# A change to a kernel

A Trainium2 kernel in raw Bass. Each change is traced through the code before it is run; then its result is given, and at the end why.

## The inputs

The reference program's inputs, by name, type and shape:

~~~text
L0_attn_x: float32 [2, 2048, 256]
L0_attn_w_qkv: float32 [256, 768]
L0_attn_w_out: float32 [256, 256]
L0_attn_b_out: float32 [256]
L0_ffn_in_proj_w: float32 [768, 256]
L0_ffn_in_proj_b: float32 [768]
L0_ffn_out_proj_w: float32 [256, 256]
L0_ffn_out_proj_b: float32 [256]
L0_ffn_gate_w: float32 [8, 256]
L0_ffn_gate_b: float32 [8]
L0_ffn_expert_w: float32 [8, 256, 256]
L0_ffn_expert_b: float32 [8, 256]
L0_ffn_ln1_w: float32 [256]
L0_ffn_ln1_b: float32 [256]
L0_ffn_ln2_w: float32 [256]
L0_ffn_ln2_b: float32 [256]
~~~

## The kernel

This version passes the check below. Parts that the changes do not touch are left out, as marked.

~~~python
from contextlib import ExitStack
import functools
import numpy as np
import concourse.bass as bass
from concourse import mybir
F32 = mybir.dt.float32
BF16 = mybir.dt.bfloat16
U32 = mybir.dt.uint32
ALU = mybir.AluOpType
ACT = mybir.ActivationFunctionType
AX_X = mybir.AxisListType.X
P = 128
E = 256
EC = E // P
B, N = 2, 2048
H, DH = 16, 16
DV = DH + 1
TB = N // P
NT = B * TB
GT = 4
GQ = GT * P
GB = TB // GT
NG = B * GB
HJ = 4
NE = 8
SLOTS = 6
KR = SLOTS * DH
NPART = 3
EPARTS = (0, 1, 2, 0, 1, 0)
STACKS = ((0, 0, 3, 0), (0, 3, 1, 0), (0, 4, 2, 0), (1, 0, 2, 0), (1, 2, 3, 0), (1, 5, 1, 0))
KRING = GB
QRING = 2
VRUN = 2
PB = VRUN * HJ
NEG = -1.0e30
EPS = 1e-5
LEAD = GT
TAIL = NT - GT
ORDER = (0, 1, 2, 3, 4, 5, 6, 7)
HALVED = (0, 7)
LATE = [GT * s + u for s in ORDER for u in range(GT)]
JOBS = [(s, hg, j0, GT // (1 + (s in HALVED))) for s in ORDER for j0 in ((0, GT // 2) if s in HALVED else (0,))
        for hg in range(H // HJ)]
NJ = len(JOBS)
def place(J):
    return ORDER.index(JOBS[J][0])
def first_diag(J):
    return GT * (JOBS[J][0] % GB)
def key_tiles(J):
    s, hg, j0, nj = JOBS[J]
    return first_diag(J) + j0 + nj
def key_tiles_before(J):
    return sum(key_tiles(x) for x in range(J))
def key_tile_at(g):
    J = 0
    while g >= key_tiles(J):
        g -= key_tiles(J)
        J += 1
    return J, g
def keys_groups(J):
    return JOBS[J][0] % GB + 1
def heads_together(cols):
    return HJ if cols == P else HJ // 2 if cols == 2 * P else 1
@functools.lru_cache(None)
def mx_list(J):
    s, hg, j0, nj = JOBS[J]
    out = []
    for c in range(keys_groups(J)):
        for j in range(j0, j0 + nj):
            cols = (j + 1) * P if c == s % GB else GQ
            n = heads_together(cols)
            out += [(c, j, h, n, cols) for h in range(0, HJ, n)]
    return out
def st_tiles(J, kb):
    s, hg, j0, nj = JOBS[J]
    return max(j0, kb - first_diag(J)), j0 + nj
@functools.lru_cache(None)
def st_list(J):
    out = []
    for kb in range(key_tiles(J)):
        lo, hi = st_tiles(J, kb)
        n = heads_together((hi - lo) * P)
        out += [(kb, h, n, (hi - lo) * P) for h in range(0, HJ, n)]
    return out
def st_last(J, kb):
    return max(i for i, x in enumerate(st_list(J)) if x[0] <= kb)
def tiles_before(J):
    return sum(x[3] for x in JOBS[:J])
def pair_count(pair):
    return sum(1 for x in range(pair % 4, pair + 1, 4) if x * 2 // GT != GB)
def loads_before(J, c):
    return sum(1 for x in range(J) if key_tiles(x) > GT * c)
def last_job(place_, u=GT - 1):
    return max((J for J in range(NJ) if place(J) == place_ and JOBS[J][2] <= u < JOBS[J][2] + JOBS[J][3]), default=-1)
def early_set(T):
    return T if T < LEAD else 0
def early_prior(T):
    return -1 if T < LEAD else 0 if T == LEAD else T - 1
def early_count(T):
    return 1 if T < LEAD else T - LEAD + 2
def late_set(T):
    return max(T - TAIL, 0)
def late_prior(T):
    return T - 1 if T <= TAIL else -1
def late_count(T):
    return T + 1 if T <= TAIL else 1
def dense_count(T):
    return T - SPARSE + 1 if T <= TAIL else 1
BANKS = 7
SHARE = {"mx": 3, "st": 3, "stage": 4}
EMPTIES = {"w_m": "w_mc", "w_o": "w_oc", "a_xT": "a_xTc", "a_q": "a_qc", "a_s": "a_exp", "a_pT": "a_pTc", "a_y": "a_yc", "a_o": "a_res", "r_rT": "r_rTc",
# ... lines 112 to 114 left out
EMPTIED_FOR = {reader: filler for filler, reader in EMPTIES.items()}
KBYTES = {"load_x": 256, "load_qk": 512, "load_out": 256, "load_in": 768, "load_b0": 128, "load_b1": 128, "load_b2": 640,
# ... lines 117 to 119 left out
INDIRECT = {"s_g": 2200, "b_g1": 2200, "b_g2": 2200, "t_sc": 2200}
SETTLE = {"PE": 200, "ACT": 150, "DVE": 150, "POOL": 120, "SP": 1700}
SPARSE = 24
CHUNK = 8
CHUNKS = SPARSE // CHUNK
BLOCKS = 2 * CHUNK + NE - 1
def stage_steps():
    rows = {}
    def add(name, T, engine, ns, *before):
        turn = {"a": -1.0, "d": 5.0, "f": 6.0, "g": 7.0, "w": -2.0}.get(name[0], 0.0) - (name[:4] == "load")
        if name[0] not in "dfg":
            turn -= 5
        rows[name, T] = engine, ns, T + turn + sum(x[0][0] == name[0] and x[1] == T for x in rows) / 32, \
            [x for x in before if x[1] >= 0]
# ... lines 134 to 138 left out
    add("w_eb", 0, "DVE", 1200, ("load_moe", 0))
# ... lines 140 to 154 left out
    for T in range(NT):
# ... lines 156 to 199 left out
    for T in range(NT):
# ... lines 201 to 235 left out
        if T < SPARSE:
# ... lines 237 to 247 left out
            add("b_load", T, "SP", 450, ("f_st", T), ("h_aff2", T - 1))
            add("b_g1", T, "POOL", 1300, ("t_tab", c), ("s_st", u + BLOCKS - 1), ("b_load", T))
            add("b_g2", T, "POOL", 1300, ("b_g1", T))
# ... lines 251 to 254 left out
            if i == CHUNK - 1:
# ... lines 256 to 262 left out
                for x in range(BLOCKS):
                    add("s_w", u + x, "SP", 900, ("t_tab", c), ("s_e", u + x - 2), ("w_o", 0))
                    add("s_g", u + x, "POOL", 1300, ("t_id", c), ("f_st", last), ("s_T", u + x - 2))
                    add("s_T", u + x, "PE", 215, ("s_g", u + x), ("s_e", u + x - 1))
                    add("s_Tc", u + x, "ACT", 300, ("s_T", u + x), ("s_e", u + x - 2))
                    add("s_e", u + x, "PE", 900, ("s_Tc", u + x), ("s_w", u + x))
                    add("s_ec", u + x, "ACT", 300, ("s_e", u + x), ("s_st", u + x - 2))
# ... lines 270 to 272 left out
            add("h_load", T, "SP", 450, ("b_g2", T), ("st0", tile), ("h_store", T - 1))
            add("h_st", T, "DVE", 330, ("b_g2", T))
# ... lines 275 to 317 left out
    def add(name, J, engine, ns, rank, *before):
        rows[name, J] = engine, ns, rank, [x for x in before if x[1] >= 0]
    for J in range(NJ):
        (s, hg, j0, nj), nk, length = JOBS[J], key_tiles(J), turn[J + 1] - turn[J]
# ... lines 322 to 326 left out
        for i, (c, j, h, heads, cols) in enumerate(mx_list(J)):
# ... lines 328 to 340 left out
        for i, (kb, h, heads, cols) in enumerate(st_list(J)):
# ... lines 342 to 361 left out
def kind_of(step):
    return step[0] if step[0] in SHARE else "stage"
# ... lines 364 to 371 left out
    for step, (_, _, _, before) in rows.items():
        before = set(before)
# ... lines 374 to 392 left out
        for engine, steps in open_steps.items() if best is None else ():
# ... lines 394 to 404 left out
        engine, ns, _, _ = rows[step]
# ... lines 406 to 428 left out
def build(nc, windows, cs, w_qk_t, w_out, in_t, in_b, wo_t, gate_t, exp_t, exp_b, rows, gate_b, out):
    order, use = plan()
    x0_dram = nc.dram_tensor("x0_scratch", (NT * P, E), F32, kind="Internal").ap()
    v_dram = nc.dram_tensor("v_scratch", (NT * P, H * DV), F32, kind="Internal").ap()
    acc_dram = nc.dram_tensor("acc_scratch", (SPARSE * P, E), F32, kind="Internal").ap()
    x1_dram = [nc.dram_tensor(f"x1{c}_scratch", (CHUNK * P, E), F32, kind="Internal").ap() for c in range(CHUNKS)]
    ys_dram = [nc.dram_tensor(f"ys{c}_scratch", (BLOCKS * P, E), F32, kind="Internal").ap() for c in range(CHUNKS)]
    id_dram = [nc.dram_tensor(f"id{c}_scratch", (BLOCKS * P, 2), U32, kind="Internal").ap() for c in range(CHUNKS)]
    parts_dram = nc.dram_tensor("parts_scratch", (NT * NPART * 2 * E, P), BF16, kind="Internal").ap()
    with ExitStack() as ctx:
        def sb(name, shape, dt=F32):
            return ctx.enter_context(nc.sbuf_tensor(name, shape, dt))
        def sem(name):
            return ctx.enter_context(nc.semaphore(name))
        small = sb("small", [P, 358])
        small_taken = 0
        def narrow(width):
            nonlocal small_taken
            small_taken += width
            return small[:, small_taken - width:small_taken]
        def four(width):
            return [narrow(width) for _ in range(4)]
# ... lines 451 to 466 left out
        b_out, b_v, b_op, g1, b1, g2, b2 = (rowv[:, i, :] for i in range(7))
        gathering = sb("gathering", [P, 4096])
        room_taken = 0
        def lodge(width):
            nonlocal room_taken
            room_taken += width
            return gathering[:, room_taken - width:room_taken]
        wslot = [lodge(EC * E).rearrange("p (c d) -> p c d", c=EC) for _ in range(2)]
        xslot, yslot = [lodge(E) for _ in range(2)], [lodge(E) for _ in range(2)]
# ... lines 476 to 480 left out
        before = hotR_before[:, CHUNK * 2 * NE:].rearrange("p (i e) -> p i e", i=CHUNK)
# ... lines 482 to 487 left out
        placed, own, ids = lodge(2 * CHUNK).bitcast(U32), lodge(4 * CHUNK).bitcast(U32), lodge(2 * BLOCKS).bitcast(U32)
        own = own.rearrange("p (i k o) -> p i k o", i=CHUNK, k=2)
        tab_w = lodge(BLOCKS).bitcast(mybir.dt.int32)
        accB, x0B, stB, mvB, rstdB, veB = lodge(E), lodge(E), lodge(6), lodge(2), lodge(1), lodge(1)
# ... lines 492 to 494 left out
        qs = sb("qs", [P, H * QRING * GQ], BF16)
        ks = sb("ks", [P, H * KRING * GQ], BF16)
        qs5 = qs[:, :].rearrange("p (r j h t) -> p r j h t", r=QRING, j=GT, h=H)
        ks5 = ks[:, :].rearrange("p (r j h t) -> p r j h t", r=KRING, j=GT, h=H)
# ... lines 499 to 504 left out
        nmp = sb("nmp", [P, P], BF16)
        nmT = sb("nmT", [NPART * GT * HJ, P], BF16)
# ... lines 507 to 512 left out
        def carve(name, width):
            nonlocal taken
            taken += width
            return [sb(name, [P, width])[:, :]] + [x[:, taken - width:taken] for x in early_room]
# ... lines 517 to 542 left out
        def halves(x):
            return x.rearrange("p (c t) -> p c t", c=EC)
# ... lines 545 to 561 left out
        eb = acc[0][0:NE, :]
# ... lines 563 to 570 left out
        bank = [ctx.enter_context(nc.psum_tensor(f"bank{i}", [P, 512], F32)) for i in range(8)]
        obank = bank[BANKS]
        def ps(*step):
            return bank[use[step][0]]
        filled = [sem(f"filled{b}") for b in range(BANKS)]
        emptied = [sem(f"emptied{b}") for b in range(BANKS)]
        def fill(*step):
            b, n = use[step]
            return filled[b], n
        def drain(*step):
            b, n = use[step]
            return emptied[b], n
        qk_loaded, out_loaded, in_loaded = sem("qk_loaded"), sem("out_loaded"), sem("in_loaded")
        b0_loaded, b1_loaded, b2_loaded = sem("b0_loaded"), sem("b1_loaded"), sem("b2_loaded")
        moe_loaded, ones_loaded, ones_rest = sem("moe_loaded"), sem("ones_loaded"), sem("ones_rest")
        consts, rows_set, scaled = sem("consts"), sem("rows_set"), sem("scaled")
        nm_ready, part0_ready, rest_ready, part1_ready, nmp_ready = (
            sem(x) for x in ("nm_ready", "part0_ready", "rest_ready", "part1_ready", "nmp_ready"))
        nm_loaded = sem("nm_loaded")
# ... lines 590 to 600 left out
        PAIR = 2 * 3 * 16
# ... lines 602 to 607 left out
        def split(T):
            return (first_parts_ready, T + 1) if T < LEAD else (parts_ready, T - LEAD + 1)
# ... lines 610 to 623 left out
        eb_loaded, eb_step, ebp_loaded = sem("eb_loaded"), sem("eb_step"), sem("ebp_loaded")
        wp_step = sem("wp_step")
        lists_ready, dummy_stored = sem("lists_ready"), sem("dummy_stored")
        hot_ready, hot12_ready, hotsum_ready, dg_ready = (
            sem(x) for x in ("hot_ready", "hot12_ready", "hotsum_ready", "dg_ready"))
        tab_step, x1_stored, ids_stored, ids_loaded = (
            sem(x) for x in ("tab_step", "x1_stored", "ids_stored", "ids_loaded"))
        acc_stored = sem("acc_stored")
        wslot_loaded, xslot_loaded, yslot_stored = (
            [sem(f"{x}{i}") for i in range(2)] for x in ("wslot_loaded", "xslot_loaded", "yslot_stored"))
        acc_loaded, gathered, hotR_step = (sem(x) for x in ("acc_loaded", "gathered", "hotR_step"))
        back_dve, back_pool, back_out = (sem(x) for x in ("back_dve", "back_pool", "back_out"))
        LISTS, TABS = 6, 12
        CONSTS, MOE_LOADS = 15, 5
        block = ctx.enter_context(nc.Block())
        @block.sync
        def _(sp):
            def x0_in_dram(T):
                return x0_stored[early_set(T)], 16 * early_count(T)
            for step in order:
# ... lines 644 to 670 left out
                elif name == "load_moe":
                    for dst, src in ((wo[:, :, :], wo_t.rearrange("(c p) d -> p c d", p=P)),
                                     (gw[:, :, :], gate_t.rearrange("(c p) d -> p c d", p=P)),
                                     (gb_sb[:, :], gate_b)):
                        sp.dma_start(dst, src).then_inc(moe_loaded, 16)
                    sp.dma_start(eb, exp_b).then_inc(eb_loaded, 16)
                elif name == "load_ebp":
                    sp.wait_ge(consts, CONSTS)
                    sp.wait_ge(eb_step, 4)
                    for i, a in enumerate(EPARTS):
                        sp.dma_start(ebp[i * NE:(i + 1) * NE, :], eparts[:, a * E:(a + 1) * E]).then_inc(ebp_loaded, 16)
                elif name == "load_ew":
                    sp.wait_ge(*fill("w_o", 0))
# ... lines 684 to 686 left out
                elif name == "load_dummy":
                    sp.wait_ge(lists_ready, LISTS)
                    for x in id_dram:
                        sp.dma_start(x.rearrange("(p t) o -> p (t o)", p=P), ids).then_inc(dummy_stored, 16)
                elif name == "f_st":
                    sp.wait_ge(*drain("f_b", T))
                    sp.wait_ge(x1_ready, T + 1)
                    sp.dma_start(x1_dram[T // CHUNK][T % CHUNK * P:(T % CHUNK + 1) * P, :], x1[0]).then_inc(x1_stored, 16)
                    sp.dma_start(acc_dram[T * P:(T + 1) * P, :], rD[0]).then_inc(acc_stored, 16)
                elif name == "t_id":
                    sp.wait_ge(ids_stored, 16 * 2 * CHUNK * (T + 1))
# ... lines 698 to 710 left out
                elif name == "s_st":
                    u, t = T, T % BLOCKS
                    sp.wait_ge(*drain("s_e", u))
                    sp.dma_start(ys_dram[u // BLOCKS][t * P:(t + 1) * P, :], yslot[u % 2]).then_inc(yslot_stored[u % 2], 16)
                elif name == "b_load":
                    sp.wait_ge(acc_stored, 16 * (T + 1))
                    if T:
                        sp.wait_ge(back_dve, 7 * (T - 1) + 4)
                    sp.dma_start(accB, acc_dram[T * P:(T + 1) * P, :]).then_inc(acc_loaded, 16)
# ... lines 720 to 723 left out
                elif name == "ones_later":
# ... lines 725 to 728 left out
                    sp.dma_start(ones[:, GT:, :], ones[:, 0:1, :].broadcast_to([NPART, (KRING - 1) * GT, H * P]))\
                        .then_inc(ones_rest, 16)
# ... lines 731 to 763 left out
                elif name[:3] == "qst":
# ... lines 765 to 772 left out
                    sp.dma_start(qs5[slot * DH:(slot + n) * DH, T // GT % QRING, T % GT],
# ... lines 774 to 792 left out
                elif name == "nm_st":
                    J = T
                    s, hg, j0, nj = JOBS[J]
                    sp.wait_ge(*drain("nm_T", J))
                    for j in range(nj):
                        sp.dma_start(qs5[KR:KR + NPART, place(J) % QRING, j0 + j, hg * HJ:(hg + 1) * HJ, :],
                                     nmT[j * NPART * HJ:(j + 1) * NPART * HJ, :]).then_inc(nm_loaded, 16)
# ... lines 800 to 815 left out
                elif name == "h_load":
                    tile = LATE[T]
                    sp.wait_ge(*x0_in_dram(tile))
                    sp.wait_ge(gathered, 32 * (T + 1))
                    if T:
                        sp.wait_ge(back_out, 16 * T)
                    sp.dma_start(x0B, x0_dram[tile * P:(tile + 1) * P, :]).then_inc(acc_loaded, 16)
                elif name == "h_store":
                    sp.wait_ge(back_dve, 7 * T + 7)
                    sp.dma_start(out[LATE[T] * P:(LATE[T] + 1) * P, :], x0B).then_inc(back_out, 16)
                elif name == "g_store":
# ... lines 827 to 833 left out
            sp.wait_ge(back_out, 16 * SPARSE)
        @block.gpsimd
        def _(pool):
# ... lines 837 to 853 left out
            for step in order:
# ... lines 855 to 928 left out
                elif name == "t_sc":
                    pool.wait_ge(tab_step, TABS * (T + 1))
                    pool.wait_ge(dummy_stored, 16 * CHUNKS)
# ... lines 932 to 934 left out
                elif name == "s_g":
                    u, t = T, T % BLOCKS
                    pool.wait_ge(ids_loaded, 16 * (u // BLOCKS + 1))
                    pool.wait_ge(x1_stored, 16 * CHUNK * (u // BLOCKS + 1))
                    if u >= 2:
                        pool.wait_ge(*fill("s_T", u - 2))
                    pool.indirect_dma_start(xslot[u % 2], None, x1_dram[u // BLOCKS], bass.IndirectOffsetOnAxis(
                        ap=ids[:, 2 * t:2 * t + 1], axis=0)).then_inc(xslot_loaded[u % 2], 16)
                elif name in ("b_g1", "b_g2"):
                    k = int(name[3]) - 1
                    u = (T // CHUNK + 1) * BLOCKS - 1
                    if k == 0:
                        pool.wait_ge(tab_step, TABS * (T // CHUNK + 1))
                        pool.wait_ge(acc_loaded, 32 * T + 16)
                        for x in (u - 1, u):
                            pool.wait_ge(yslot_stored[x % 2], 16 * (x // 2 + 1))
                    else:
                        pool.wait_ge(gathered, 32 * T + 16)
                    pool.indirect_dma_start(accB, None, ys_dram[T // CHUNK], bass.IndirectOffsetOnAxis(
                        ap=placed[:, 2 * (T % CHUNK) + k:2 * (T % CHUNK) + k + 1], axis=0), compute_op=ALU.add)\
                        .then_inc(gathered, 16)
                elif name == "h_rstd2":
                    pool.wait_ge(back_dve, 7 * T + 2)
                    if T:
                        pool.wait_ge(back_pool, 5 * T)
# ... lines 960 to 962 left out
                elif name == "h_xb":
                    if T == 0:
                        pool.wait_ge(b2_loaded, 16)
                    pool.wait_ge(acc_loaded, 32 * T + 32)
                    pool.wait_ge(back_pool, 5 * T + 2)
                    pool.tensor_tensor(x0B, x0B, b2, ALU.add).then_inc(back_pool, 1)
                elif name == "h_rstd3":
                    pool.wait_ge(back_dve, 7 * T + 6)
                    pool.wait_ge(back_pool, 5 * T + 3)
                    pool.tensor_scalar(veB, mvB[:, 1:2], EPS, None, ALU.add).then_inc(back_pool, 1)
# ... lines 973 to 1006 left out
        def _(act):
            def copy(o, i, scale=1.0):
                return nc.scalar.activation(o, i, ACT.Copy, scale=scale)
            for step in order:
# ... lines 1011 to 1034 left out
                elif name == "nm_Tc":
                    J = T
                    act.wait_ge(*fill("nm_T", J))
                    if J:
                        act.wait_ge(nm_loaded, 16 * tiles_before(J))
# ... lines 1040 to 1042 left out
                elif name == "o_evac":
                    J = T
# ... lines 1045 to 1095 left out
                elif name == "s_ec":
                    u = T
                    act.wait_ge(*fill("s_e", u))
                    if u >= 2:
                        act.wait_ge(yslot_stored[u % 2], 16 * (u // 2))
                    t = u % BLOCKS
                    act.wait_ge(ids_loaded, 16 * (u // BLOCKS + 1))
                    copy(yslot[u % 2], bk[:, 0:E], ids[:, 2 * t + 1:2 * t + 2].bitcast(F32)).then_inc(emptied[b], 1)
                elif name in ("f_e1c", "f_e3c"):
                    k = int(name[3])
# ... lines 1106 to 1113 left out
        def _(dve):
            v = nc.vector
            for step in order:
# ... lines 1117 to 1141 left out
                elif name in ("nm_b", "nm_c", "nm_d", "nm_e"):
                    nj = JOBS[T][3]
                    whole, rest = (x[:, 0:nj * HJ].rearrange("p (j h) -> p j h", j=nj) for x in (nm, nmd))
                    part = [nmp[:, 0:nj * NPART * HJ].rearrange("p (j a h) -> p j a h", j=nj, a=NPART)[:, :, a, :]
# ... lines 1146 to 1326 left out
                    def spread(x, n):
                        return x.unsqueeze(1).broadcast_to([P, n, NE])
# ... lines 1329 to 1344 left out
                elif name == "w_eb":
                    part = [eparts[:, a * E:(a + 1) * E] for a in range(NPART)]
                    dve.wait_ge(eb_loaded, 16)
                    v.tensor_copy(part[0], eb).then_inc(eb_step, 1)
                    dve.wait_ge(eb_step, 1)
                    v.tensor_tensor(eb, eb, part[0], ALU.subtract).then_inc(eb_step, 1)
                    dve.wait_ge(eb_step, 2)
                    v.tensor_copy(part[1], eb).then_inc(eb_step, 1)
                    dve.wait_ge(eb_step, 3)
                    v.tensor_tensor(part[2], eb, part[1], ALU.subtract).then_inc(eb_step, 1)
# ... lines 1355 to 1396 left out
                elif name == "f_gt":
                    dve.wait_ge(top_ready, T + 1)
                    if T == 0:
                        dve.wait_ge(lists_ready, LISTS)
                    elif T % CHUNK == 0:
                        dve.wait_ge(ids_stored, 16 * 2 * T)
                    v.tensor_copy(own[:, T % CHUNK, :, 1].bitcast(F32), top8[:, 0:2]).then_inc(dg_ready, 1)
                elif name == "t_tab":
# ... lines 1405 to 1411 left out
                    if T:
                        dve.wait_ge(gathered, 32 * CHUNK * T)
                        dve.wait_ge(tab_step, n0)
                    v.tensor_scalar(tab_c, bk[:, 0:NE], 1.0 / P, None, ALU.mult).then_inc(emptied[b], 1)
                    dve.wait_ge(*drain("t_cnt", T))
                    v.tensor_tensor(G, tab_c.unsqueeze(2).broadcast_to(by_e), iota8.unsqueeze(1).broadcast_to(by_e),
# ... lines 1418 to 1445 left out
                elif name in ("f_e0c", "f_e2c"):
# ... lines 1447 to 1452 left out
                    v.scalar_tensor_tensor(out=acc[f], in0=bk[:, E:2 * E], scalar=wts[f][:, 2 * k + 1:2 * k + 2],
                                           in1=acc[f], op0=ALU.mult, op1=ALU.add).then_inc(emptied[b], 1)
                elif name == "h_st":
                    dve.wait_ge(gathered, 32 * (T + 1))
                    if T:
                        dve.wait_ge(back_dve, 7 * T)
                    v.bn_stats(stB, accB).then_inc(back_dve, 1)
                elif name == "h_mv":
                    dve.wait_ge(back_dve, 7 * T + 1)
                    v.bn_aggr(mvB, stB).then_inc(back_dve, 1)
                elif name == "h_norm2":
                    dve.wait_ge(back_dve, 7 * T + 2)
                    v.scalar_tensor_tensor(out=accB, in0=accB, scalar=mvB[:, 0:1], in1=g2, op0=ALU.subtract,
                                           op1=ALU.mult).then_inc(back_dve, 1)
                elif name == "h_aff2":
                    dve.wait_ge(back_dve, 7 * T + 3)
                    dve.wait_ge(back_pool, 5 * T + 3)
                    v.scalar_tensor_tensor(out=x0B, in0=accB, scalar=rstdB[:, 0:1], in1=x0B, op0=ALU.mult,
                                           op1=ALU.add).then_inc(back_dve, 1)
                elif name == "h_zst":
                    dve.wait_ge(back_dve, 7 * T + 4)
                    v.bn_stats(stB, x0B).then_inc(back_dve, 1)
                elif name == "h_zmv":
                    dve.wait_ge(back_dve, 7 * T + 5)
                    v.bn_aggr(mvB, stB).then_inc(back_dve, 1)
                elif name == "h_norm3":
                    dve.wait_ge(back_pool, 5 * T + 5)
                    v.tensor_scalar(x0B, x0B, mvB[:, 0:1], rstdB[:, 0:1], ALU.subtract, ALU.mult)\
                        .then_inc(back_dve, 1)
                elif name == "g_y":
                    dve.wait_ge(esum_ready, T - SPARSE + 1)
# ... lines 1484 to 1517 left out
        def _(pe):
# ... lines 1519 to 1521 left out
            for step in order:
# ... lines 1523 to 1529 left out
                if name == "mx":
# ... lines 1531 to 1548 left out
                    for x in range(heads):
                        head = hg * HJ + h + x
                        last = mm(bk[:, x * cols:(x + 1) * cols].rearrange("p (n t) -> p n t", t=P),
                                  qs5[0:KR, pos % QRING, j, head, :], ks5[0:KR, kslot, 0:cols // P, head, :],
# ... lines 1553 to 1560 left out
                elif name == "st":
# ... lines 1562 to 1566 left out
                    if J == i == 0:
                        pe.wait_ge(ones_loaded, 16)
                    if i == 0 and place(J) == 1 and hg == 0:
                        pe.wait_ge(ones_rest, 16)
                    if i == 0:
                        pe.wait_ge(nm_loaded, 16 * tiles_before(J + 1))
# ... lines 1573 to 1576 left out
                    for x in range(heads):
                        head = hg * HJ + h + x
                        last = mm(bk[:, x * cols:(x + 1) * cols].rearrange("p (n t) -> p n t", t=P),
                                  ks5[0:KR + NPART, kslot, kb % GT, head, :],
                                  qs5[0:KR + NPART, place(J) % QRING, lo:hi, head, :],
# ... lines 1582 to 1739 left out
def kernel(L0_attn_x, L0_attn_w_qkv, L0_attn_w_out, L0_attn_b_out, L0_ffn_in_proj_w, L0_ffn_in_proj_b,
# ... lines 1741 to 1775 left out
    args = [nc.dram_tensor(n, a.shape, mybir.dt.from_np(a.dtype), kind="ExternalInput").ap()
            for n, a in arrays.items()]
    args.append(nc.dram_tensor("out", (NT * P, E), F32, kind="ExternalOutput").ap())
# ... lines 1779 to 1782 left out
~~~

## The check

Each version is built for the chip and then run in the instruction-level simulator with its race detector on. The run must end, and the outputs must be finite and agree with the reference within bounds. A version can fail by a data race, a semaphore race, a deadlock, NaN or inf, wrong values, a read of memory that it has not written, or a refusal by the build. The simulator fills memory that was never written with NaN and refuses most reads of bytes that still belong to an earlier tile.

## Change 1, to the kernel above

~~~diff
--- before.py
+++ after.py
@@ -84,8 +84,6 @@
     return out
 def st_last(J, kb):
     return max(i for i, x in enumerate(st_list(J)) if x[0] <= kb)
-def tiles_before(J):
-    return sum(x[3] for x in JOBS[:J])
 def pair_count(pair):
     return sum(1 for x in range(pair % 4, pair + 1, 4) if x * 2 // GT != GB)
 def loads_before(J, c):
@@ -117,7 +115,7 @@
           "load_moe": 300, "load_ew": 2048, "st0": 128, "vstore": 136, "pst": 384, "d_load": 128, "g_load": 128,
           "g_store": 128, "f_st": 256, "t_id": 100, "s_w": 256, "s_st": 128, "b_load": 128, **{f"{'qk'[x[0]]}st{k % 3}": 64 * x[2] for k, x in enumerate(STACKS)},
           **{f"kh{hg}{k}": 16 * STACKS[3 + k][2] for k in range(3) for hg in range(H // HJ)}, **{f"vload{c}": 136 for c in range(GB)}}
-INDIRECT = {"s_g": 2200, "b_g1": 2200, "b_g2": 2200, "t_sc": 2200}
+INDIRECT = {"s_g": 3600, "b_g1": 4000, "b_g2": 5000, "t_sc": 3600}
 SETTLE = {"PE": 200, "ACT": 150, "DVE": 150, "POOL": 120, "SP": 1700}
 SPARSE = 24
 CHUNK = 8
@@ -136,7 +134,7 @@
         add(name, 0, "SP", 1600 if name == "load_moe" else 500,
             *[("kst2", GT - 1)] * (name in late_loads), *[("w_o", 0)] * (name == "load_ew"))
         rows[name, 0] = *rows[name, 0][:2], -6.99 + k / 8, rows[name, 0][3]
-    add("w_eb", 0, "DVE", 1200, ("load_moe", 0))
+    add("w_eb", 0, "DVE", 1200, ("load_moe", 0), ("load_ew", 0), ("w_scale", 0))
     add("load_ebp", 0, "SP", 2700, ("w_eb", 0))
     rows["w_eb", 0] = *rows["w_eb", 0][:2], -0.5, rows["w_eb", 0][3]
     rows["load_ebp", 0] = *rows["load_ebp", 0][:2], -0.5, rows["load_ebp", 0][3]
@@ -245,9 +243,9 @@
             add("f_st", T, "SP", 900, ("f_acc0", T))
             i = T % CHUNK
             last = c * CHUNK + CHUNK - 1
-            add("b_load", T, "SP", 450, ("f_st", T), ("h_aff2", T - 1))
-            add("b_g1", T, "POOL", 1300, ("t_tab", c), ("s_st", u + BLOCKS - 1), ("b_load", T))
-            add("b_g2", T, "POOL", 1300, ("b_g1", T))
+            add("b_load", T, "SP", 450, ("f_st", T), ("h_aff2", T - 2), ("s_st", u + BLOCKS - 1))
+            add("b_g1", T, "POOL", 1900, ("t_tab", c), ("s_st", u + BLOCKS - 1), ("b_load", T))
+            add("b_g2", T, "POOL", 1900, ("b_g1", T))
             back = c * CHUNK + CHUNK - 1 + 6 + 1.2 + (2.6 + 0.5 * i if c < CHUNKS - 1 else 1.3 + 0.25 * i)
             rows["b_load", T] = *rows["b_load", T][:2], back - 0.3, rows["b_load", T][3]
             rows["b_g1", T] = *rows["b_g1", T][:2], back - 0.2, rows["b_g1", T][3]
@@ -263,15 +261,15 @@
                 for x in range(BLOCKS):
                     add("s_w", u + x, "SP", 900, ("t_tab", c), ("s_e", u + x - 2), ("w_o", 0))
                     add("s_g", u + x, "POOL", 1300, ("t_id", c), ("f_st", last), ("s_T", u + x - 2))
-                    add("s_T", u + x, "PE", 215, ("s_g", u + x), ("s_e", u + x - 1))
+                    add("s_T", u + x, "PE", 215, ("s_g", u + x), ("s_Tc", u + x - 1))
                     add("s_Tc", u + x, "ACT", 300, ("s_T", u + x), ("s_e", u + x - 2))
                     add("s_e", u + x, "PE", 900, ("s_Tc", u + x), ("s_w", u + x))
-                    add("s_ec", u + x, "ACT", 300, ("s_e", u + x), ("s_st", u + x - 2))
+                    add("s_ec", u + x, "ACT", 300, ("s_e", u + x), ("s_st", u + x - 2), *[("h_store", c * CHUNK - 1)] * (x < 2))
                     add("s_st", u + x, "SP", 900, ("s_ec", u + x))
                     for k, name in enumerate(("s_w", "s_g", "s_T", "s_Tc", "s_e", "s_ec", "s_st")):
                         rows[name, u + x] = *rows[name, u + x][:2], base + 0.1 + (2.5 if c < CHUNKS - 1 else 1.2) * x / BLOCKS + k / 100, rows[name, u + x][3]
-            add("h_load", T, "SP", 450, ("b_g2", T), ("st0", tile), ("h_store", T - 1))
-            add("h_st", T, "DVE", 330, ("b_g2", T))
+            add("h_load", T, "SP", 450, ("st0", tile), ("h_store", T - 2), ("s_st", u + BLOCKS - 1))
+            add("h_st", T, "DVE", 330, ("b_g2", T), ("h_norm3", T - 1))
             add("h_mv", T, "DVE", 100, ("h_st", T))
             add("h_rstd2", T, "POOL", 950, ("h_mv", T))
             add("h_xb", T, "POOL", 700, ("h_load", T), ("h_rstd2", T))
@@ -488,13 +486,14 @@
         placed, own, ids = lodge(2 * CHUNK).bitcast(U32), lodge(4 * CHUNK).bitcast(U32), lodge(2 * BLOCKS).bitcast(U32)
         own = own.rearrange("p (i k o) -> p i k o", i=CHUNK, k=2)
         tab_w = lodge(BLOCKS).bitcast(mybir.dt.int32)
-        accB, x0B, stB, mvB, rstdB, veB = lodge(E), lodge(E), lodge(6), lodge(2), lodge(1), lodge(1)
+        accB, x0B = [lodge(E), yslot[0]], [lodge(E), yslot[1]]
+        stB, mvB, rstdB, veB = lodge(6), lodge(2), lodge(1), lodge(1)
         assert room_taken <= 4096
         wqkt = ew[:, 0, 0:2 * EC * E].rearrange("p (c d) -> p c d", c=2 * EC)
         woutn = ew[:, 1, 0:EC * E].rearrange("p (c d) -> p c d", c=EC)
         qs = sb("qs", [P, H * QRING * GQ], BF16)
         ks = sb("ks", [P, H * KRING * GQ], BF16)
-        qs5 = qs[:, :].rearrange("p (r j h t) -> p r j h t", r=QRING, j=GT, h=H)
+        qs6 = qs[:, :].rearrange("p (r g j h t) -> p r g j h t", r=QRING, g=H // HJ, j=GT, h=HJ)
         ks5 = ks[:, :].rearrange("p (r j h t) -> p r j h t", r=KRING, j=GT, h=H)
         ones = ks[KR:KR + NPART, :].rearrange("p (n c) -> p n c", n=KRING * GT)
         vcur = sb("vcur", [P, TB, HJ, DV])
@@ -582,7 +581,7 @@
             return emptied[b], n
         qk_loaded, out_loaded, in_loaded = sem("qk_loaded"), sem("out_loaded"), sem("in_loaded")
         b0_loaded, b1_loaded, b2_loaded = sem("b0_loaded"), sem("b1_loaded"), sem("b2_loaded")
-        moe_loaded, ones_loaded, ones_rest = sem("moe_loaded"), sem("ones_loaded"), sem("ones_rest")
+        moe_loaded, ones_loaded = sem("moe_loaded"), sem("ones_loaded")
         consts, rows_set, scaled = sem("consts"), sem("rows_set"), sem("scaled")
         nm_ready, part0_ready, rest_ready, part1_ready, nmp_ready = (
             sem(x) for x in ("nm_ready", "part0_ready", "rest_ready", "part1_ready", "nmp_ready"))
@@ -621,9 +620,9 @@
             sem(x) for x in ("x0fb_ready", "y_ready", "st2_ready", "mv2_ready", "ve2_ready", "rstd2_ready"))
         xh2_ready, z_ready, st3_ready, mv3_ready, ve3_ready, rstd3_ready, ob_ready = (
             sem(x) for x in ("xh2_ready", "z_ready", "st3_ready", "mv3_ready", "ve3_ready", "rstd3_ready", "ob_ready"))
-        eb_loaded, eb_step, ebp_loaded = sem("eb_loaded"), sem("eb_step"), sem("ebp_loaded")
+        ebp_loaded = sem("ebp_loaded")
         wp_step = sem("wp_step")
-        lists_ready, dummy_stored = sem("lists_ready"), sem("dummy_stored")
+        lists_ready = sem("lists_ready")
         hot_ready, hot12_ready, hotsum_ready, dg_ready = (
             sem(x) for x in ("hot_ready", "hot12_ready", "hotsum_ready", "dg_ready"))
         tab_step, x1_stored, ids_stored, ids_loaded = (
@@ -631,11 +630,17 @@
         acc_stored = sem("acc_stored")
         wslot_loaded, xslot_loaded, yslot_stored = (
             [sem(f"{x}{i}") for i in range(2)] for x in ("wslot_loaded", "xslot_loaded", "yslot_stored"))
-        acc_loaded, gathered, hotR_step = (sem(x) for x in ("acc_loaded", "gathered", "hotR_step"))
-        back_dve, back_pool, back_out = (sem(x) for x in ("back_dve", "back_pool", "back_out"))
+        hotR_step = sem("hotR_step")
+        acc_loaded, residual_loaded, gathered, back_out = (
+            [sem(f"{x}{i}") for i in range(2)] for x in ("acc_loaded", "residual_loaded", "gathered", "back_out"))
+        back_dve, back_pool = sem("back_dve"), sem("back_pool")
         LISTS, TABS = 6, 12
         CONSTS, MOE_LOADS = 15, 5
         block = ctx.enter_context(nc.Block())
+        def blocks_stored(engine, T):
+            last = (T // CHUNK + 1) * BLOCKS - 1
+            for x in (last - 1, last):
+                engine.wait_ge(yslot_stored[x % 2], 16 * (x // 2 + 1))
         @block.sync
         def _(sp):
             def x0_in_dram(T):
@@ -673,10 +678,10 @@
                                      (gw[:, :, :], gate_t.rearrange("(c p) d -> p c d", p=P)),
                                      (gb_sb[:, :], gate_b)):
                         sp.dma_start(dst, src).then_inc(moe_loaded, 16)
-                    sp.dma_start(eb, exp_b).then_inc(eb_loaded, 16)
+                    sp.dma_start(eb, exp_b).then_inc(moe_loaded, 16)
                 elif name == "load_ebp":
                     sp.wait_ge(consts, CONSTS)
-                    sp.wait_ge(eb_step, 4)
+                    sp.wait_ge(scaled, 2 + 4)
                     for i, a in enumerate(EPARTS):
                         sp.dma_start(ebp[i * NE:(i + 1) * NE, :], eparts[:, a * E:(a + 1) * E]).then_inc(ebp_loaded, 16)
                 elif name == "load_ew":
@@ -687,14 +692,14 @@
                 elif name == "load_dummy":
                     sp.wait_ge(lists_ready, LISTS)
                     for x in id_dram:
-                        sp.dma_start(x.rearrange("(p t) o -> p (t o)", p=P), ids).then_inc(dummy_stored, 16)
+                        sp.dma_start(x.rearrange("(p t) o -> p (t o)", p=P), ids).then_inc(ids_stored, 16)
                 elif name == "f_st":
                     sp.wait_ge(*drain("f_b", T))
                     sp.wait_ge(x1_ready, T + 1)
                     sp.dma_start(x1_dram[T // CHUNK][T % CHUNK * P:(T % CHUNK + 1) * P, :], x1[0]).then_inc(x1_stored, 16)
                     sp.dma_start(acc_dram[T * P:(T + 1) * P, :], rD[0]).then_inc(acc_stored, 16)
                 elif name == "t_id":
-                    sp.wait_ge(ids_stored, 16 * 2 * CHUNK * (T + 1))
+                    sp.wait_ge(ids_stored, 16 * (CHUNKS + 2 * CHUNK * (T + 1)))
                     if T:
                         for x in range(T * BLOCKS - 2, T * BLOCKS):
                             sp.wait_ge(xslot_loaded[x % 2], 16 * (x // 2 + 1))
@@ -714,9 +719,10 @@
                     sp.dma_start(ys_dram[u // BLOCKS][t * P:(t + 1) * P, :], yslot[u % 2]).then_inc(yslot_stored[u % 2], 16)
                 elif name == "b_load":
                     sp.wait_ge(acc_stored, 16 * (T + 1))
-                    if T:
-                        sp.wait_ge(back_dve, 7 * (T - 1) + 4)
-                    sp.dma_start(accB, acc_dram[T * P:(T + 1) * P, :]).then_inc(acc_loaded, 16)
+                    if T >= 2:
+                        sp.wait_ge(back_dve, 7 * (T - 2) + 4)
+                    blocks_stored(sp, T)
+                    sp.dma_start(accB[T % 2], acc_dram[T * P:(T + 1) * P, :]).then_inc(acc_loaded[T % 2], 16)
                 elif name == "ones":
                     sp.wait_ge(rows_set, 2)
                     sp.dma_start(ones[:, 1:GT, :], ones[:, 0:1, :].broadcast_to([NPART, GT - 1, H * P]))\
@@ -726,8 +732,9 @@
                         sp.wait_ge(*drain("r_v", x))
                         for stored in (x0_stored, parts_stored, v_stored):
                             sp.wait_ge(stored[x], 16)
+                    sp.wait_ge(ones_loaded, 16)
                     sp.dma_start(ones[:, GT:, :], ones[:, 0:1, :].broadcast_to([NPART, (KRING - 1) * GT, H * P]))\
-                        .then_inc(ones_rest, 16)
+                        .then_inc(ones_loaded, 16)
                 elif name == "st0":
                     sp.wait_ge(x0_ready, T + 1)
                     sp.dma_start(x0_dram[T * P:(T + 1) * P, :], x0[e]).then_inc(x0_stored[e], 16)
@@ -770,7 +777,7 @@
                     if pair >= 4:
                         sp.wait_ge(q_loaded[pair % 4], PAIR * (pair // 4))
                     r0 = tile * (NPART * 2 * E) + a * E
-                    sp.dma_start(qs5[slot * DH:(slot + n) * DH, T // GT % QRING, T % GT],
+                    sp.dma_start(qs6[slot * DH:(slot + n) * DH, T // GT % QRING, :, T % GT],
                                  parts_dram[r0:r0 + n * E, :].rearrange("(d h) t -> d h t", h=H))\
                         .then_inc(q_loaded[pair % 4], 16)
                 elif name[:5] == "vload":
@@ -794,9 +801,8 @@
                     J = T
                     s, hg, j0, nj = JOBS[J]
                     sp.wait_ge(*drain("nm_T", J))
-                    for j in range(nj):
-                        sp.dma_start(qs5[KR:KR + NPART, place(J) % QRING, j0 + j, hg * HJ:(hg + 1) * HJ, :],
-                                     nmT[j * NPART * HJ:(j + 1) * NPART * HJ, :]).then_inc(nm_loaded, 16)
+                    sp.dma_start(qs6[KR:KR + NPART, place(J) % QRING, hg, j0:j0 + nj].rearrange("a j h t -> a (j h t)"),
+                                 nmT[0:nj * NPART * HJ, :]).then_inc(nm_loaded, 16)
                 elif name in ("d_load", "g_load"):
                     tile = LATE[T]
                     sp.wait_ge(*x0_in_dram(tile))
@@ -816,13 +822,13 @@
                 elif name == "h_load":
                     tile = LATE[T]
                     sp.wait_ge(*x0_in_dram(tile))
-                    sp.wait_ge(gathered, 32 * (T + 1))
-                    if T:
-                        sp.wait_ge(back_out, 16 * T)
-                    sp.dma_start(x0B, x0_dram[tile * P:(tile + 1) * P, :]).then_inc(acc_loaded, 16)
+                    if T >= 2:
+                        sp.wait_ge(back_out[T % 2], 16 * (T // 2))
+                    blocks_stored(sp, T)
+                    sp.dma_start(x0B[T % 2], x0_dram[tile * P:(tile + 1) * P, :]).then_inc(residual_loaded[T % 2], 16)
                 elif name == "h_store":
                     sp.wait_ge(back_dve, 7 * T + 7)
-                    sp.dma_start(out[LATE[T] * P:(LATE[T] + 1) * P, :], x0B).then_inc(back_out, 16)
+                    sp.dma_start(out[LATE[T] * P:(LATE[T] + 1) * P, :], x0B[T % 2]).then_inc(back_out[T % 2], 16)
                 elif name == "g_store":
                     sp.wait_ge(ob_ready, T - SPARSE + 1)
                     sp.dma_start(out[LATE[T] * P:(LATE[T] + 1) * P, :], x0f[f]).then_inc(out_stored[f], 16)
@@ -831,7 +837,8 @@
                     sp.wait_ge(done[early_set(x)], 16 * early_count(x))
             for T in range(TAIL, NT):
                 sp.wait_ge(out_stored[late_set(T)], 16 * dense_count(T))
-            sp.wait_ge(back_out, 16 * SPARSE)
+            for x in range(2):
+                sp.wait_ge(back_out[x], 16 * (SPARSE // 2))
         @block.gpsimd
         def _(pool):
             pool.memset(idf[:, :], 0.0).then_inc(consts, 1)
@@ -928,7 +935,8 @@
                     pool.memset(ids, 0).then_inc(lists_ready, 1)
                 elif name == "t_sc":
                     pool.wait_ge(tab_step, TABS * (T + 1))
-                    pool.wait_ge(dummy_stored, 16 * CHUNKS)
+                    if T == 0:
+                        pool.wait_ge(ids_stored, 16 * CHUNKS)
                     for x in range(2 * CHUNK):
                         pool.indirect_dma_start(id_dram[T], bass.IndirectOffsetOnAxis(ap=placed[:, x:x + 1], axis=0),
                                                 own[:, x // 2, x % 2, :], None).then_inc(ids_stored, 16)
@@ -942,17 +950,15 @@
                         ap=ids[:, 2 * t:2 * t + 1], axis=0)).then_inc(xslot_loaded[u % 2], 16)
                 elif name in ("b_g1", "b_g2"):
                     k = int(name[3]) - 1
-                    u = (T // CHUNK + 1) * BLOCKS - 1
                     if k == 0:
                         pool.wait_ge(tab_step, TABS * (T // CHUNK + 1))
-                        pool.wait_ge(acc_loaded, 32 * T + 16)
-                        for x in (u - 1, u):
-                            pool.wait_ge(yslot_stored[x % 2], 16 * (x // 2 + 1))
+                        pool.wait_ge(acc_loaded[T % 2], 16 * (T // 2 + 1))
+                        blocks_stored(pool, T)
                     else:
-                        pool.wait_ge(gathered, 32 * T + 16)
-                    pool.indirect_dma_start(accB, None, ys_dram[T // CHUNK], bass.IndirectOffsetOnAxis(
+                        pool.wait_ge(gathered[T % 2], 32 * (T // 2) + 16)
+                    pool.indirect_dma_start(accB[T % 2], None, ys_dram[T // CHUNK], bass.IndirectOffsetOnAxis(
                         ap=placed[:, 2 * (T % CHUNK) + k:2 * (T % CHUNK) + k + 1], axis=0), compute_op=ALU.add)\
-                        .then_inc(gathered, 16)
+                        .then_inc(gathered[T % 2], 16)
                 elif name == "h_rstd2":
                     pool.wait_ge(back_dve, 7 * T + 2)
                     if T:
@@ -963,9 +969,9 @@
                 elif name == "h_xb":
                     if T == 0:
                         pool.wait_ge(b2_loaded, 16)
-                    pool.wait_ge(acc_loaded, 32 * T + 32)
+                    pool.wait_ge(residual_loaded[T % 2], 16 * (T // 2 + 1))
                     pool.wait_ge(back_pool, 5 * T + 2)
-                    pool.tensor_tensor(x0B, x0B, b2, ALU.add).then_inc(back_pool, 1)
+                    pool.tensor_tensor(x0B[T % 2], x0B[T % 2], b2, ALU.add).then_inc(back_pool, 1)
                 elif name == "h_rstd3":
                     pool.wait_ge(back_dve, 7 * T + 6)
                     pool.wait_ge(back_pool, 5 * T + 3)
@@ -1036,7 +1042,7 @@
                     J = T
                     act.wait_ge(*fill("nm_T", J))
                     if J:
-                        act.wait_ge(nm_loaded, 16 * tiles_before(J))
+                        act.wait_ge(nm_loaded, 16 * J)
                     nj = JOBS[J][3]
                     rows_nm = NPART * nj * HJ
                     copy(nmT[0:rows_nm, :], bk[0:rows_nm, 0:P // 2].bitcast(BF16)).then_inc(emptied[b], 1)
@@ -1098,6 +1104,8 @@
                     act.wait_ge(*fill("s_e", u))
                     if u >= 2:
                         act.wait_ge(yslot_stored[u % 2], 16 * (u // 2))
+                    if u >= BLOCKS and u % BLOCKS < 2:
+                        act.wait_ge(back_out[1], 16 * (u // BLOCKS * CHUNK // 2))
                     t = u % BLOCKS
                     act.wait_ge(ids_loaded, 16 * (u // BLOCKS + 1))
                     copy(yslot[u % 2], bk[:, 0:E], ids[:, 2 * t + 1:2 * t + 2].bitcast(F32)).then_inc(emptied[b], 1)
@@ -1142,7 +1150,7 @@
                 elif name in ("nm_b", "nm_c", "nm_d", "nm_e"):
                     nj = JOBS[T][3]
                     whole, rest = (x[:, 0:nj * HJ].rearrange("p (j h) -> p j h", j=nj) for x in (nm, nmd))
-                    part = [nmp[:, 0:nj * NPART * HJ].rearrange("p (j a h) -> p j a h", j=nj, a=NPART)[:, :, a, :]
+                    part = [nmp[:, 0:nj * NPART * HJ].rearrange("p (a j h) -> p a j h", j=nj, a=NPART)[:, a]
                             for a in range(NPART)]
                     if name == "nm_b":
                         if T == 0:
@@ -1344,14 +1352,14 @@
                         v.tensor_tensor(slots[:, 5, :], wrest, slots[:, 3, :], ALU.subtract).then_inc(wp_step, 1)
                 elif name == "w_eb":
                     part = [eparts[:, a * E:(a + 1) * E] for a in range(NPART)]
-                    dve.wait_ge(eb_loaded, 16)
-                    v.tensor_copy(part[0], eb).then_inc(eb_step, 1)
-                    dve.wait_ge(eb_step, 1)
-                    v.tensor_tensor(eb, eb, part[0], ALU.subtract).then_inc(eb_step, 1)
-                    dve.wait_ge(eb_step, 2)
-                    v.tensor_copy(part[1], eb).then_inc(eb_step, 1)
-                    dve.wait_ge(eb_step, 3)
-                    v.tensor_tensor(part[2], eb, part[1], ALU.subtract).then_inc(eb_step, 1)
+                    dve.wait_ge(moe_loaded, 16 * MOE_LOADS)
+                    v.tensor_copy(part[0], eb).then_inc(scaled, 1)
+                    dve.wait_ge(scaled, 2 + 1)
+                    v.tensor_tensor(eb, eb, part[0], ALU.subtract).then_inc(scaled, 1)
+                    dve.wait_ge(scaled, 2 + 2)
+                    v.tensor_copy(part[1], eb).then_inc(scaled, 1)
+                    dve.wait_ge(scaled, 2 + 3)
+                    v.tensor_tensor(part[2], eb, part[1], ALU.subtract).then_inc(scaled, 1)
                 elif name == "f_acc0":
                     dve.wait_ge(*fill("f_b", T))
                     dve.wait_ge(x1_ready, T + 1)
@@ -1399,7 +1407,7 @@
                     if T == 0:
                         dve.wait_ge(lists_ready, LISTS)
                     elif T % CHUNK == 0:
-                        dve.wait_ge(ids_stored, 16 * 2 * T)
+                        dve.wait_ge(ids_stored, 16 * (CHUNKS + 2 * T))
                     v.tensor_copy(own[:, T % CHUNK, :, 1].bitcast(F32), top8[:, 0:2]).then_inc(dg_ready, 1)
                 elif name == "t_tab":
                     n0 = TABS * T
@@ -1410,7 +1418,8 @@
                     for x in range(CHUNK):
                         dve.wait_ge(*drain("f_rk", T * CHUNK + x))
                     if T:
-                        dve.wait_ge(gathered, 32 * CHUNK * T)
+                        for x in range(2):
+                            dve.wait_ge(gathered[x], 16 * CHUNK * T)
                         dve.wait_ge(tab_step, n0)
                     v.tensor_scalar(tab_c, bk[:, 0:NE], 1.0 / P, None, ALU.mult).then_inc(emptied[b], 1)
                     dve.wait_ge(*drain("t_cnt", T))
@@ -1453,31 +1462,31 @@
                     v.scalar_tensor_tensor(out=acc[f], in0=bk[:, E:2 * E], scalar=wts[f][:, 2 * k + 1:2 * k + 2],
                                            in1=acc[f], op0=ALU.mult, op1=ALU.add).then_inc(emptied[b], 1)
                 elif name == "h_st":
-                    dve.wait_ge(gathered, 32 * (T + 1))
+                    dve.wait_ge(gathered[T % 2], 32 * (T // 2 + 1))
                     if T:
                         dve.wait_ge(back_dve, 7 * T)
-                    v.bn_stats(stB, accB).then_inc(back_dve, 1)
+                    v.bn_stats(stB, accB[T % 2]).then_inc(back_dve, 1)
                 elif name == "h_mv":
                     dve.wait_ge(back_dve, 7 * T + 1)
                     v.bn_aggr(mvB, stB).then_inc(back_dve, 1)
                 elif name == "h_norm2":
                     dve.wait_ge(back_dve, 7 * T + 2)
-                    v.scalar_tensor_tensor(out=accB, in0=accB, scalar=mvB[:, 0:1], in1=g2, op0=ALU.subtract,
+                    v.scalar_tensor_tensor(out=accB[T % 2], in0=accB[T % 2], scalar=mvB[:, 0:1], in1=g2, op0=ALU.subtract,
                                            op1=ALU.mult).then_inc(back_dve, 1)
                 elif name == "h_aff2":
                     dve.wait_ge(back_dve, 7 * T + 3)
                     dve.wait_ge(back_pool, 5 * T + 3)
-                    v.scalar_tensor_tensor(out=x0B, in0=accB, scalar=rstdB[:, 0:1], in1=x0B, op0=ALU.mult,
+                    v.scalar_tensor_tensor(out=x0B[T % 2], in0=accB[T % 2], scalar=rstdB[:, 0:1], in1=x0B[T % 2], op0=ALU.mult,
                                            op1=ALU.add).then_inc(back_dve, 1)
                 elif name == "h_zst":
                     dve.wait_ge(back_dve, 7 * T + 4)
-                    v.bn_stats(stB, x0B).then_inc(back_dve, 1)
+                    v.bn_stats(stB, x0B[T % 2]).then_inc(back_dve, 1)
                 elif name == "h_zmv":
                     dve.wait_ge(back_dve, 7 * T + 5)
                     v.bn_aggr(mvB, stB).then_inc(back_dve, 1)
                 elif name == "h_norm3":
                     dve.wait_ge(back_pool, 5 * T + 5)
-                    v.tensor_scalar(x0B, x0B, mvB[:, 0:1], rstdB[:, 0:1], ALU.subtract, ALU.mult)\
+                    v.tensor_scalar(x0B[T % 2], x0B[T % 2], mvB[:, 0:1], rstdB[:, 0:1], ALU.subtract, ALU.mult)\
                         .then_inc(back_dve, 1)
                 elif name == "g_y":
                     dve.wait_ge(esum_ready, T - SPARSE + 1)
@@ -1549,7 +1558,7 @@
                     for x in range(heads):
                         head = hg * HJ + h + x
                         last = mm(bk[:, x * cols:(x + 1) * cols].rearrange("p (n t) -> p n t", t=P),
-                                  qs5[0:KR, pos % QRING, j, head, :], ks5[0:KR, kslot, 0:cols // P, head, :],
+                                  qs6[0:KR, pos % QRING, head // HJ, j, head % HJ, :], ks5[0:KR, kslot, 0:cols // P, head, :],
                                   start=heads < HJ, stop=x == HJ - 1 or not diag)
                         if diag and heads < HJ:
                             last = mm(bk[:, x * cols + j * P:x * cols + (j + 1) * P], idb[:, :], maskb[:, :],
@@ -1567,9 +1576,9 @@
                     if J == i == 0:
                         pe.wait_ge(ones_loaded, 16)
                     if i == 0 and place(J) == 1 and hg == 0:
-                        pe.wait_ge(ones_rest, 16)
+                        pe.wait_ge(ones_loaded, 32)
                     if i == 0:
-                        pe.wait_ge(nm_loaded, 16 * tiles_before(J + 1))
+                        pe.wait_ge(nm_loaded, 16 * (J + 1))
                     kslot = ((s // GB) * GB + kb // GT) % KRING
                     if heads == HJ:
                         mm(bk[:, :].rearrange("p (h t) -> p h t", h=HJ), maskb[:, :],
@@ -1578,7 +1587,7 @@
                         head = hg * HJ + h + x
                         last = mm(bk[:, x * cols:(x + 1) * cols].rearrange("p (n t) -> p n t", t=P),
                                   ks5[0:KR + NPART, kslot, kb % GT, head, :],
-                                  qs5[0:KR + NPART, place(J) % QRING, lo:hi, head, :],
+                                  qs6[0:KR + NPART, place(J) % QRING, head // HJ, lo:hi, head % HJ, :],
                                   start=heads < HJ, stop=x == HJ - 1 or not diag)
                         if diag and heads < HJ:
                             last = mm(bk[:, x * cols:x * cols + P], maskb[:, :], idb[:, :], start=False, stop=True)
~~~

### Trace

1. Hunks in order.
   - `tiles_before` is removed; `INDIRECT` costs and `w_eb`'s plan predecessors change.
   - `b_load`, `b_g1`, `b_g2`, `s_T`, `s_ec`, `h_load` and `h_st` get new plan edges or costs.
   - `accB`, `x0B` become pairs whose second members are `yslot[0]`, `yslot[1]`.
   - `qs5` becomes `qs6`, with the head group outside the tile.
   - `ones_rest`, `eb_loaded`, `eb_step`, `dummy_stored` are folded into `ones_loaded`, `moe_loaded`, `scaled`, `ids_stored`.
   - `acc_loaded`, `gathered`, `back_out` become pairs; `residual_loaded` is new.
   - `blocks_stored` is new, used by `b_load`, `h_load`, `b_g1`.
   - `nm_st` becomes one DMA; `nmp` is ordered (a j h); `nm_loaded` counts jobs.
   - `s_ec` gains a wait on `back_out[1]`; `t_tab`, the `h_*` steps, `mx` and `st` follow the new names.

2. Do `accB[1]` and `x0B[1]` overwrite block outputs still being stored? For T=1, `blocks_stored(sp, 1)` takes last=22: x=21 waits slot 1 at 176, x=22 waits slot 0 at 192. Slot 0 holds u=0,2,..,22, twelve stores; slot 1 holds eleven. Both full counts match. For chunk 1, last=45 gives slot 0 (x=44) 23 and slot 1 (x=45) 23, again exact. The DMA has finished reading when its full count arrives.

3. The reverse direction: can `s_ec` of chunk 1 overwrite tile 7's buffers? u=23 (slot 1) and u=24 (slot 0) both satisfy `u % BLOCKS < 2` and wait `back_out[1]` at 16*(1*8//2)=64, the stores of tiles 1, 3, 5, 7. A finished `h_store(7)` follows `h_norm3`, hence `h_aff2`, the last reader of `accB[1]`. For chunk 2, u=46 and 47 wait 128, eight odd tiles. The plan holds `("h_store", c * CHUNK - 1)` for x<2. Ordered both ways.

4. Paired counters. `b_load(2)` waits `back_dve` 4, so `h_aff2(0)` has read `accB[0]`. `acc_loaded[0]` then reaches 32 and `b_g1(2)` waits 16*(1+1)=32. `b_g2(2)` waits `gathered[0]` 48, and `h_st(2)` waits 64. At T=23, `h_st` waits 32*12=384 on `gathered[1]`, twelve odd tiles of two gathers. The two accumulates stay serialized by the `gathered` wait, which the Trainium skill's DMA page requires for two accumulates on one destination. `t_tab(1)` waits 128 on each of the pair: four tiles by 32. The final waits of 192 on `back_out` are twelve stores per parity.

5. `h_load` no longer waits for the gather. Its target is the x0 buffer, not acc. `h_load(2)` waits `back_out[0]` 16, the store of tile 0. `h_xb(2)` waits `residual_loaded[0]` 32. `stB`, `mvB` and `rstdB` remain single, but `h_st(T)` still waits `back_dve, 7 * T` and `h_rstd2` still waits 7T+2. No overlap is found here.

6. Layout of `qs6`. Head 5 becomes g=1, h=1 in `mx` and `st`; `qst` writes `qs6[..., :, T % GT]`, whose (g h t) order equals h=16 of the source. For `nm_st` with nj=4, source rows are a*16+j*4+h, and `nm_*` writes `p (a j h)` at `[:, a]`, so transposed rows have the same order. The destination per a is 4*4*128 contiguous elements, and 3*2048 equals 48*128. The old code already paired a [3,4,128] destination with [12,128] rows, so unequal dim counts are accepted. With nj=2, 24 rows match 3*1024. `nm_Tc(J)` waits 16*J, one DMA per job; `st` waits 16*(J+1).

7. `ones_loaded`: the second DMA is issued after SP waits 16, so the first increments are complete before any of the second. PE's 16 and later 32 each have one meaning.

8. `ids_stored`: three dummy stores give 48. `t_sc(0)` waits 48 before its sixteen scatters, so 48 means the dummies. `f_gt(8)` waits 16*(3+16)=304 and `t_id(0)` also 304, which is 48+256. `t_sc(1)` follows `t_tab(1)`, which follows `f_gt(8)`'s 304. Nothing mixes.

9. `scaled`: `w_eb` waits 3, 4, 5 and `load_ebp` 6, on a base of 2 from `w_scale`. The new `("w_scale", 0)` and `("load_ew", 0)` edges put `w_eb` behind both in the plan. At run time `load_ew` waits `fill("w_o", 0)`; whether that wait implies both scaling increments is not printed. The bare count is consistent.

10. `moe_loaded`: which DMAs increment it? In `load_moe`, `wo`, `gw`, `gb_sb` give three, 48. The change adds a fourth there: `sp.dma_start(eb, exp_b).then_inc(moe_loaded, 16)`. `load_ew` follows with its body left out. The constant `CONSTS, MOE_LOADS = 15, 5` is unaltered, and `w_eb` now waits `moe_loaded` at 16*5=80.

11. What was the total before? `MOE_LOADS` exists in the passing code as the count of loads on that semaphore. If a hidden reader waits 80, the passing code must supply five increments, or that reader would never proceed. Three are printed, so two come from unseen code; `EC` = 2 halves of `ew` in `load_ew` would give exactly that. No hunk touches those lines, so they remain. With `eb` moved in, the total is 6, i.e. 96.

12. Could the total instead be five after the change? That needs four before, with no old wait using the constant as it stands. The hidden lines do not exclude it. But an old wait for all four loads would then be 64, also unedited, and could be met with one load missing, unless it lies after `w_eb`'s wait.

13. Consequence with six: at 80, five DMAs' worth of increments may come from any of the six. The increments of different DMAs in flight together are unordered: the Trainium skill's DMA page says completion is not FIFO per issuing engine, and that when DMAs in flight share a semaphore, a later one's increments can fill the count for an earlier one. So `v.tensor_copy(part[0], eb)` can pass without its own load being named by the wait. The `load_ew` wait on `w_o` does not show that `eb`'s DMA completed. Any old reader of `gw` or `ew` at 80 has the same ambiguity. The removed `eb_loaded` wait named that one DMA; nothing replaces it.

14. Remaining places: room in `gathering` is unchanged, since `accB` and `x0B` still lodge 2*E. Semaphores rise by one net: four removed, five added. Whether the total keeps within the limit cannot be told from the print. The `s_T` edge to `s_Tc(u-1)` changes the plan's order; the bank waits stay with the plan.

15. Weighing. The riskiest new sharing, `yslot` with the pairs, closes by `blocks_stored` and the `back_out[1]` wait. The one place that does not close is `moe_loaded`: one more increment against an unchanged count of 5. The most probable first failure is a semaphore race on that wait. The doubt is the unseen body of `load_ew` and the unseen readers.

Verdict before the run: it fails with a semaphore race (chance of passing: 37 in 100).

### Result

The version failed with a semaphore race.

~~~text
SemaphoreRace: DVE (I-10101) waits for semaphore $120 moe_loaded >= 80, which can be met by SP (I-177) (incremented it to 16), SP (I-178) (incremented it to 32), SP (I-179) (incremented it to 48), SP (I-180) (incremented it to 64), SP (I-183) (incremented it to 80) and also by SP (I-178) (incremented it to 32), SP (I-179) (incremented it to 48), SP (I-180) (incremented it to 64), SP (I-183) (incremented it to 80), SP (I-184) (incremented it to 96): on hardware the wait may pass after either.
~~~

## Trying a fix

Steps 10, 11 and 13 found it: SP has six increments on `moe_loaded`, I-177 to I-180, I-183 and I-184, but DVE I-10101 waits for 80. The message's second set omits I-177. The added `eb` increment requires `MOE_LOADS` to be 6.

~~~diff
--- before.py
+++ after.py
@@ -636,5 +636,5 @@
         back_dve, back_pool = sem("back_dve"), sem("back_pool")
         LISTS, TABS = 6, 12
-        CONSTS, MOE_LOADS = 15, 5
+        CONSTS, MOE_LOADS = 15, 6
         block = ctx.enter_context(nc.Block())
         def blocks_stored(engine, T):
~~~

With `MOE_LOADS` at 6, `w_eb` waits for 96, the whole total in the message, so no load can stand in for another. The new plan edge from `load_ew` to `w_eb` keeps the last loads ahead. The risks are a left-out reader that uses a literal count, and a second fault, perhaps on `scaled`, that this race hid. The printed counters of the other folded semaphores recount cleanly, so passing is likelier. Chance of passing: 83 in 100.

The patched version stopped with an error in the simulator.

~~~text
RuntimeError: Attempt to update semaphore #236 ids_stored in software dma but it must start at 0 and instead its value is 48
~~~

### A second try, on top of the first

The first race is gone; another fault it hid now shows. The change put the three `load_dummy` stores, issued by SP, on `ids_stored`: 3 * 16 = 48. `t_sc(0)` waits for that 48, then its `indirect_dma_start` on Pool increments the same semaphore, and the simulator requires a software DMA's semaphore to start at 0. `ids_stored` must again count scatters only, so its two later counts lose `CHUNKS`. A new semaphore is tight: if numbers follow the declarations, `ids_stored` at 236 puts `back_pool` at 255. `acc_loaded[0]` serves instead: SP alone increments it, and `b_g1` is its only printed reader. `b_load(0)` waits for block stores that follow `t_sc(0)`, so 48 still means the dummies. The paired `gathered` and `xslot_loaded` show only Pool increments.

~~~diff
--- before.py
+++ after.py
@@ -693,5 +693,5 @@
                     sp.wait_ge(lists_ready, LISTS)
                     for x in id_dram:
-                        sp.dma_start(x.rearrange("(p t) o -> p (t o)", p=P), ids).then_inc(ids_stored, 16)
+                        sp.dma_start(x.rearrange("(p t) o -> p (t o)", p=P), ids).then_inc(acc_loaded[0], 16)
                 elif name == "f_st":
                     sp.wait_ge(*drain("f_b", T))
@@ -700,5 +700,5 @@
                     sp.dma_start(acc_dram[T * P:(T + 1) * P, :], rD[0]).then_inc(acc_stored, 16)
                 elif name == "t_id":
-                    sp.wait_ge(ids_stored, 16 * (CHUNKS + 2 * CHUNK * (T + 1)))
+                    sp.wait_ge(ids_stored, 16 * 2 * CHUNK * (T + 1))
                     if T:
                         for x in range(T * BLOCKS - 2, T * BLOCKS):
@@ -937,5 +937,5 @@
                     pool.wait_ge(tab_step, TABS * (T + 1))
                     if T == 0:
-                        pool.wait_ge(ids_stored, 16 * CHUNKS)
+                        pool.wait_ge(acc_loaded[0], 16 * CHUNKS)
                     for x in range(2 * CHUNK):
                         pool.indirect_dma_start(id_dram[T], bass.IndirectOffsetOnAxis(ap=placed[:, x:x + 1], axis=0),
@@ -953,5 +953,5 @@
                     if k == 0:
                         pool.wait_ge(tab_step, TABS * (T // CHUNK + 1))
-                        pool.wait_ge(acc_loaded[T % 2], 16 * (T // 2 + 1))
+                        pool.wait_ge(acc_loaded[T % 2], 16 * (T // 2 + 1 + CHUNKS * (1 - T % 2)))
                         blocks_stored(pool, T)
                     else:
@@ -1408,5 +1408,5 @@
                         dve.wait_ge(lists_ready, LISTS)
                     elif T % CHUNK == 0:
-                        dve.wait_ge(ids_stored, 16 * (CHUNKS + 2 * T))
+                        dve.wait_ge(ids_stored, 16 * 2 * T)
                     v.tensor_copy(own[:, T % CHUNK, :, 1].bitcast(F32), top8[:, 0:2]).then_inc(dg_ready, 1)
                 elif name == "t_tab":
~~~

The scatters now find `ids_stored` at 0, and `t_id(0)` and `f_gt(8)` wait for 256, as in the passing kernel. `acc_loaded[0]` holds 48 before `b_load(0)` adds 16, so `b_g1(0)` waits for 64 and `b_g1(2)` for 80; odd tiles keep their counts. No semaphore is added. The risk is a later fault in the shared buffers or the new layout, where the recounts found none. Chance of passing: 81 in 100.

The patched version passed the check.

The run confirms both mends together: 96 on `moe_loaded`, and `ids_stored` left to the scatters. It does not test either mend alone, and the patched version was not run on a chip. The patch cures both faults. At 96 `w_eb` waits for all six loads, though it reads only that of `eb`; this comes with the shared semaphore, which the patch keeps. Any left-out wait that uses `MOE_LOADS` is raised with it. It gives up the dummies' place on `ids_stored`, while `dummy_stored` stays removed, and `acc_loaded[0]` now carries a base of 48. No further place to mend shows in the print.

## Why change 1 failed

Two rules decide the case. The first is the race message's own: a wait must not be meetable by different sets of increments. In the passing kernel `eb_loaded` named the load of `eb` alone, so `w_eb` did not depend on a shared total.

The second is that a semaphore which a software DMA increments must be 0 when the first such DMA uses it. The simulator states this. The Trainium skill's DMA page likewise says to dedicate a semaphore, at 0 at first DMA use. `dummy_stored` protected the scatters before: the stores from SP counted there, so `ids_stored` was untouched until `t_sc(0)`. The change's line `sp.dma_start(x.rearrange("(p t) o -> p (t o)", p=P), ids).then_inc(ids_stored, 16)` broke that. Its counts of 48 and 304 were consistent, so no arithmetic on waits exposes it.

A chip could be harmed by the first fault: at 80 the missing load may be that of `eb`, which `v.tensor_copy(part[0], eb)` then reads; this was not run.

The trace in hindsight. The verdict was right: steps 10, 11 and 13 decided it. Step 11 inferred two increments from the constant, with `load_ew` left out; the message's count of six confirms the number and settles the doubt of step 12, though the step that issues the last two is not printed. Step 8 counted `ids_stored` correctly but closed it with "Nothing mixes", which is false: stores issued by SP and software scatters from Pool were mixed, and the semaphore was at 48 when the scatters began. The first try's forecast rested on the same kind of recount. Step 15's "The one place that does not close is `moe_loaded`" is therefore false as well. Step 9's base of 2 on `scaled` rested on unseen lines; the patched version passed with it.

To carry over. When a DMA's increment is moved onto a semaphore that other DMAs use, recount every increment and check each wait, including waits on an unedited constant: an increment that the wait does not count must be ordered after the wait or after the increments that it counts. Where nothing orders the increments, as here, the wait has to take the whole total. Check also who issues the DMAs: a semaphore for software DMAs must be 0 at their first use, however well the counts agree.
